# A change to a kernel

A Trainium2 kernel in Tile. Each change is traced through the code before it is run; then its result is given, and at the end why.

## The inputs

From the reference program:

~~~python
kernel_name = 'mk_gnn_resnorm_d2_gnn_r32_e14e48'
~~~

The reference program's inputs, by name, type and shape:

~~~text
x: float32 [3125, 64]
src: int32 [100000]
dst: int32 [100000]
edge_attr_3: float32 [100000, 3]
edge_weight1: float32 [100000, 1]
L0_gnn_Wi: float32 [128, 64]
L0_gnn_bi: float32 [128]
L0_gnn_Wq: float32 [4, 128, 128]
L0_gnn_bq: float32 [4, 128]
L0_gnn_Wk: float32 [4, 128, 128]
L0_gnn_bk: float32 [4, 128]
L0_gnn_Wv: float32 [4, 128, 128]
L0_gnn_bv: float32 [4, 128]
L0_gnn_Ws: float32 [4, 128, 128]
L0_gnn_bs: float32 [4, 128]
L0_gnn_Wbeta: float32 [4, 1, 384]
L0_gnn_ln_g: float32 [4, 128]
L0_gnn_ln_b: float32 [4, 128]
L0_gnn_W1: float32 [4, 512, 128]
L0_gnn_b1: float32 [4, 512]
L0_gnn_W2: float32 [4, 128, 512]
L0_gnn_b2: float32 [4, 128]
L0_gnn_Wo: float32 [64, 128]
L0_gnn_bo: float32 [64]
L1_gnn_mw1: float32 [144, 128]
L1_gnn_mb1: float32 [128]
L1_gnn_mw2: float32 [128, 64]
L1_gnn_mb2: float32 [64]
L1_gnn_uw1: float32 [128, 64]
L1_gnn_ub1: float32 [64]
L1_gnn_uw2: float32 [64, 64]
L1_gnn_ub2: float32 [64]
L1_gnn_ln_g: float32 [64]
L1_gnn_ln_b: float32 [64]
~~~

## The kernel

This version passes the check below. Parts that the changes do not touch are left out, as marked.

~~~python
from contextlib import ExitStack
import concourse.bass as bass
import concourse.tile as tile
from concourse import mybir
from concourse.masks import make_identity
from concourse._compat import with_exitstack
F32 = mybir.dt.float32
BF16 = mybir.dt.bfloat16
I32 = mybir.dt.int32
AF = mybir.ActivationFunctionType
ALU = mybir.AluOpType
AX = mybir.AxisListType
ET = mybir.EngineType
PSUM = bass.MemoryType.PSUM
DRAM = bass.MemoryType.DRAM
P = 128
N = 3125
NT = (N + P - 1) // P
NP = NT * P
E = 100000
EP = 125
EC = E // EP
IC = 2
IS = IC * P
NR = (E + IS - 1) // IS
SR = 4
ER = (NR + SR - 1) // SR * SR * IC
NI = NR + NT - 1
GC = 4
GS = GC * P
HEADS = 8
DH = 16
DX = DH + 1
HID = 128
IB = 16
BC = IB * IC
GB = BC // GC
NBAT = (NI + IB - 1) // IB
NIT = NBAT * IB
NCH = NIT * IC
NG = NCH // GC
NC = (NCH + P - 1) // P
NCP = NC * P
DT = 4
SPB = 16
CI = 164
CC = CI * IC
# ... lines 48 to 52 left out
ORDER = [i * IC + c for c in range(IC) for i in range(GC // IC)]
GH = GC // IC * HEADS
LAG = GB + 6
IN_TILE = "tile numbers are clamped to the node tiles when they are computed"
def bcast(ap, dims):
    return bass.AP(tensor=ap.tensor, offset=ap.offset, ap=dims)
class Consts:
    def __init__(self, nc, pool):
        self.ident = pool.tile([P, P], F32, name="ident")
        make_identity(nc, self.ident)
        self.iota = pool.tile([P, P], F32, name="iota")
        nc.gpsimd.iota(self.iota, pattern=[[1, P]], base=0, channel_multiplier=0,
                       allow_small_or_imprecise_dtypes=True)
        self.ones = pool.tile([P, P], F32, name="ones")
        nc.vector.memset(self.ones, 1.0)
        self.part = pool.tile([P, 1], F32, name="part")
        nc.gpsimd.iota(self.part, pattern=[[0, 1]], base=0, channel_multiplier=1,
                       allow_small_or_imprecise_dtypes=True)
def counting_sort(tc, k, dst, dst_c, src_c, w_c, ed_d):
    nc = tc.nc
    with tc.tile_pool(name="sort", bufs=1) as one, tc.tile_pool(name="sortw", bufs=3) as work, \
# ... lines 74 to 102 left out
        for c in range(0, EC, 100):
            nc.vector.tensor_tensor(
                hot_hi[:, c:c + 100, :],
                k.iota[:EP, :NT].unsqueeze(1).to_broadcast([EP, 100, NT]),
                hi_f[:, c:c + 100].unsqueeze(2).to_broadcast([EP, 100, NT]), op=ALU.is_equal)
        def hot_lo(c, n):
            t = work.tile([EP, n, P], BF16, name=f"hot_lo{n}")
            nc.vector.tensor_tensor(
                t, k.iota[:EP, :].unsqueeze(1).to_broadcast([EP, n, P]),
                lo_f[:, c:c + n].unsqueeze(2).to_broadcast([EP, n, P]), op=ALU.is_equal)
# ... lines 113 to 122 left out
        nc.vector.tensor_scalar(upper, k.iota, k.part, None, op0=ALU.is_gt)
# ... lines 124 to 128 left out
        nc.vector.tensor_tensor_scan(tend, tot, tot, 0.0, op0=ALU.add, op1=ALU.bypass)
# ... lines 130 to 134 left out
        before = one.tile([EP, EP], F32, name="before")
        nc.vector.tensor_scalar(before, k.iota[:EP, :EP], k.part[:EP], None, op0=ALU.is_lt)
        run_ps = ps1.tile([P, NT], F32, name="run_ps")
        nc.tensor.matmul(run_ps, k.ident, base, start=True, stop=False, skip_group_check=True)
        run = base
        for c in range(0, EC, GC):
# ... lines 141 to 145 left out
            nc.vector.tensor_scalar(hot_t, lo_row, k.part, None, op0=ALU.is_equal)
            t = hot_lo(c, GC)
            rank = work.tile([EP, 2, GC], F32, name="rank")
            for i in range(GC):
# ... lines 150 to 152 left out
                nc.tensor.matmul(run_ps, t[:, i, :], hot_hi[:, c + i, :], start=False,
                                 stop=False, skip_group_check=True)
                run = work.tile([P, NT], F32, name="run")
                nc.scalar.copy(run, run_ps)
                same = work.tile([EP, EP], F32, name="same")
                nc.vector.scalar_tensor_tensor(
                    same, node_row[:, i * EP:(i + 1) * EP], dst_f[:, c + i:c + i + 1], before,
                    op0=ALU.is_equal, op1=ALU.mult, accum_out=rank[:, 0, i:i + 1])
                at = work.tile([EP, NT], F32, name="at")
                nc.vector.scalar_tensor_tensor(
                    at, at_ps[:EP], 1.0, hot_hi[:, c + i, :],
                    op0=ALU.mult, op1=ALU.mult, accum_out=rank[:, 1, i:i + 1])
            slot = work.tile([EP, GC], I32, name="slot")
            nc.vector.tensor_add(slot, rank[:, 0, :], rank[:, 1, :])
            for i in range(GC):
                st = nc.gpsimd.indirect_dma_start(
                    out=ed_d.rearrange("r (s j) -> (r s) j", j=3),
                    out_offset=bass.IndirectOffsetOnAxis(ap=slot[:, i:i + 1], axis=0),
                    in_=rec[:, c + i, :], in_offset=None)
                tc.declare_no_dep(st.ins, group="scatter", reason="each edge has its own place")
                tc.add_to_no_dep_group("scatter", st.ins)
def order_edges(tc, k, edges, dst, dst_c, src_c, w_c, dram):
    nc = tc.nc
    ed_d = dram.tile([ER, 3 * P], I32, name="ed_d")
    with tc.tile_pool(name="order", bufs=1) as one, \
# ... lines 178 to 183 left out
        nc.vector.tensor_reduce(downs, down, axis=AX.X, op=ALU.add)
# ... lines 185 to 195 left out
def sort_edges(tc, k, ed_d, keep, dram, keep2):
    nc = tc.nc
    tg = keep.tile([1, NCP // IC], I32, name="tg")
    src_i = keep.tile([P, NCP], I32, name="src_i")
    dloc = keep.tile([P, NCP], F32, name="dloc")
    last = keep2.tile([P, 2, NCP - C0], F32, name="last")
    window = keep2.tile([1, NCP - C0], I32, name="window")
    begins_d = dram.tile([NIT, IS + 1], BF16, name="begins_d")
    chain_d = dram.tile([NBAT, 2 * (IB + 1)], BF16, name="chain_d")
    goes_on = keep.tile([1, NBAT], F32, name="goes_on")
# ... lines 206 to 212 left out
    with tc.tile_pool(name="sort2", bufs=1) as one, tc.tile_pool(name="sort2w", bufs=2) as work, \
            tc.tile_pool(name="sort2p", bufs=2, space=PSUM) as ps, \
            tc.tile_pool(name="sort2q", bufs=1, space=PSUM) as ps1:
        H = ER // IC // SR
# ... lines 217 to 219 left out
        step = one.tile([H, SR], F32, name="step")
        nc.vector.tensor_copy(step, first)
        less = one.tile([H, SR], F32, name="less")
        nc.vector.tensor_single_scalar(less, step, float(DT), op=ALU.is_lt)
# ... lines 224 to 226 left out
        nc.vector.tensor_reduce(n_low, less_ps, axis=AX.X, op=ALU.add)
        nc.vector.tensor_scalar(n_low, n_low, -1.0, 0.0, op0=ALU.add, op1=ALU.max)
        nc.vector.tensor_scalar_add(n_low, n_low, float(DT))
        nc.vector.tensor_scalar(step, step, k.part[:H], None, op0=ALU.add)
        diag = one.tile([H, SR, H], F32, name="diag")
        for c in range(SR):
            nc.vector.tensor_scalar(diag[:, c, :], k.ident[:H, :H], step[:, c:c + 1],
                                    float(c * H), op0=ALU.add, op1=ALU.add)
            nc.vector.tensor_mul(diag[:, c, :], diag[:, c, :], k.ident[:H, :H])
# ... lines 236 to 243 left out
        nc.vector.tensor_single_scalar(part_i, chunk, IC - 1, op=ALU.bitwise_and)
        nc.vector.tensor_single_scalar(chunk, chunk, IC.bit_length() - 1,
# ... lines 246 to 250 left out
        nc.vector.tensor_scalar(item, item, n_low, None, op0=ALU.add)
# ... lines 252 to 255 left out
        row = one.tile([P, NC], F32, name="row")
        for c in range(NC):
            upto = work.tile([P, SR * H], F32, name="upto", bufs=1)
            nc.vector.tensor_scalar(upto, steps, item[:, c:c + 1], None, op0=ALU.is_le,
                                    op1=ALU.add, accum_out=row[:, c:c + 1])
        nc.vector.tensor_scalar(row, row, -1.0, 0.0, op0=ALU.add, op1=ALU.max)
# ... lines 262 to 267 left out
        nc.vector.scalar_tensor_tensor(at_row, row, float(IC), part_f, op0=ALU.mult, op1=ALU.add)
        rec = one.tile([P, NC, P, 3], I32, name="rec")
        for c in range(NC):
            nc.gpsimd.indirect_dma_start(
                out=rec[:, c].rearrange("p s j -> p (s j)"), out_offset=None, in_=ed_d[:],
                in_offset=bass.IndirectOffsetOnAxis(ap=at_row[:, c:c + 1], axis=0))
        tdiag = one.tile([P, NC, P], F32, name="tdiag")
        for c in range(NC):
            nc.vector.tensor_scalar(tdiag[:, c, :], k.ident, tile_f[:, c:c + 1], None,
                                    op0=ALU.mult)
        for c in range(0, NC, GC):
# ... lines 279 to 283 left out
            nc.vector.tensor_scalar_min(tg[:, c * P // IC:(c + n) * P // IC],
                                        t_ps[:, :n * P:IC], float(NT - 1))
# ... lines 286 to 289 left out
        nc.vector.tensor_single_scalar(low_tile, tile_f, float(DT), op=ALU.is_lt)
        nc.vector.tensor_scalar_mul(tile_f, tile_f, float(P))
        nc.vector.tensor_sub(sl[:, 1], sl[:, 2], tile_f.unsqueeze(2).to_broadcast([P, NC, P]))
# ... lines 293 to 307 left out
        for c in range(NC):
            t_ps = ps.tile([P, 2, P], F32, name="t_ps")
            for j in range(2):
                nc.tensor.transpose(t_ps[:, j, :], sl[:, j, c, :], k.ident)
# ... lines 312 to 317 left out
        nc.vector.tensor_scalar(local, ins, -1000.0, 1000.0, op0=ALU.mult, op1=ALU.add)
        nc.vector.tensor_add(local, local, sl[:, 1, c0:])
        lo = one.tile([P, m], F32, name="lo")
        nc.vector.tensor_reduce(lo, local, axis=AX.X, op=ALU.min)
        nc.vector.tensor_scalar(lo, lo, float(P - DW), 0.0, op0=ALU.min, op1=ALU.max)
        nc.vector.tensor_sub(local, sl[:, 1, c0:], lo.unsqueeze(2).to_broadcast([P, m, P]))
        nc.vector.tensor_mul(ins, ins, low_tile[:, c0:].unsqueeze(2).to_broadcast([P, m, P]))
# ... lines 325 to 327 left out
        nc.vector.tensor_reduce(bad, wide.rearrange("p c s -> p (c s)"), axis=AX.X, op=ALU.max)
# ... lines 329 to 331 left out
        nc.vector.tensor_single_scalar(off, n_low, float(NIT - SPB * IB), op=ALU.is_lt)
# ... lines 333 to 335 left out
        n_bad = keep.tile([1, 1], I32, name="n_bad")
# ... lines 337 to 341 left out
        nc.vector.scalar_tensor_tensor(place[:, 0], place[:, 1], -float(P), sl[:, 0, c0:],
                                       op0=ALU.mult, op1=ALU.add)
        nc.vector.scalar_tensor_tensor(place[:, 1], place[:, 1], float(DW), local,
                                       op0=ALU.mult, op1=ALU.add)
        nc.vector.scalar_tensor_tensor(place[:, 1], place[:, 1], 1.0, ins,
                                       op0=ALU.add, op1=ALU.mult)
        nc.vector.tensor_scalar_add(place[:, 1], place[:, 1], -1.0)
        for c in range(m):
            t_ps = ps.tile([P, 2, P], F32, name="t_ps")
            for j in range(2):
                nc.tensor.transpose(t_ps[:, j, :], place[:, j, c, :], k.ident)
            nc.vector.tensor_copy(last[:, :, c * P:(c + 1) * P], t_ps)
        nc.vector.tensor_add(lo, lo, tile_f[:, c0:])
        for c in range(m):
            nc.vector.tensor_scalar(tdiag[:, c, :], k.ident, lo[:, c:c + 1], None, op0=ALU.mult)
# ... lines 357 to 359 left out
        nc.vector.tensor_scalar_min(window, w_ps[:, :m * P], float(DT * P - DW))
# ... lines 361 to 373 left out
        chain = one.tile([1, NBAT, 2, IB + 1], BF16, name="chain")
        nc.vector.memset(chain, -BIG)
        for d in range(3):
            col = one.tile([P, nb], F32, name=f"ccol{d}")
            if d < 2:
                nc.vector.tensor_reduce(col, begins[:, :, d:d + IS], axis=AX.X, op=ALU.min)
            else:
                nc.vector.tensor_copy(col, begins[:, :, 0])
            row_ps = ps.tile([1, nb, P], F32, name="crow")
            for b in range(nb):
                nc.tensor.transpose(row_ps[:, b, :], col[:, b:b + 1], k.ident)
            row = row_ps.rearrange("o n p -> o (n p)")[:, :NIT].rearrange(
                "o (n b) -> o n b", b=IB)
            if d == 0:
                nc.vector.tensor_copy(chain[:, :, 0, 1:], row)
            elif d == 1:
                nc.vector.tensor_copy(chain[:, :, 1, :IB - 1], row[:, :, :IB - 1])
            else:
                nc.vector.tensor_single_scalar(goes_on, row[:, :, 0], 0.0, op=ALU.is_equal)
        nc.sync.dma_start(chain_d.rearrange("n c -> (n c)").unsqueeze(0),
                          chain.rearrange("o n d b -> o (n d b)"))
    general = nc.values_load(n_bad[0:1, 0:1], min_val=0, max_val=P * 3)
    return dict(tg=tg, src_i=src_i, dloc=dloc, begins_d=begins_d, chain_d=chain_d,
                goes_on=goes_on, drow_d=drow_d, wrow_d=wrow_d, last=last, window=window,
# ... lines 398 to 405 stand in the diff
        self.into = [keep.tile([1, IB, HEADS], F32, name=f"into{i}") for i in range(2)]
        nc.vector.memset(self.into[1], -BIG)
# ... lines 408 to 414 stand in the diff
        nc.vector.tensor_copy(col, col_ps)
# ... lines 416 to 422 stand in the diff
                              row_ps.rearrange("o (b h) -> o b h", h=HEADS))
    def steps(self, n, alpha, ex):
        nc, work = self.tc.nc, self.work
        rows, after = self.rows[n % 2], self.rows[(n + 1) % 2]
        begins = work.tile([P, IS + 1], BF16, name="begins")
        nc.sync.dma_start(begins, bcast(self.s["begins_d"][n * IB:, :],
                                        [[IS + 1, IB], [0, HEADS], [1, IS + 1]]))
        chain = work.tile([1, 2, HEADS * (IB + 1)], BF16, name="chain")
        for d in range(2):
            nc.sync.dma_start(chain[:, d, :].rearrange("o (h b) -> o h b", h=HEADS),
# ... lines 433 to 449 stand in the diff
        nc.vector.tensor_copy(self.into[0].rearrange("o b h -> o h b"), state[:, :, :IB])
        nc.vector.tensor_copy(after[:, :, 0:1], state[:, :, IB:])
        col = yield from self.column(self.into[0])
        nc.vector.tensor_tensor_scan(fwd, begins[:, :IS], at_f, col, op0=ALU.add, op1=ALU.max)
        top = work.tile([P, IS], F32, name="top", bufs=1)
        def backward(init):
            nc.vector.tensor_tensor_scan(top[:, ::-1], begins[:, 1:][:, ::-1], fwd[:, ::-1], init,
                                         op0=ALU.add, op1=ALU.max)
        backward(-BIG)
        back = work.tile([1, HEADS, IB + 1], F32, name="back")
        nc.vector.memset(back[:, :, IB:], -BIG)
        yield from self.row(top[:, 0:1], back[:, :, :IB])
        flat = back.rearrange("o h b -> o (h b)")[:, ::-1]
        nc.vector.tensor_tensor_scan(flat, chain[:, 1, ::-1], flat, -BIG,
                                     op0=ALU.add, op1=ALU.max)
        nc.vector.tensor_copy(self.into[1][:, :IB - 1, :].rearrange("o b h -> o h b"),
                              back[:, :, 1:IB])
        col = yield from self.column(self.into[1])
        backward(col)
        nc.vector.tensor_sub(at_f, at_f, top)
        if n:
# ... lines 471 to 477 stand in the diff
        yield
        nc.scalar.activation(at_f, at_f, AF.Exp, scale=1.0 / DH ** 0.5)
# ... lines 480 to 496 stand in the diff
            nc.vector.tensor_scalar_add(self.scale, scale_ps, 1.0)
def tile_numbers(nc, tg, g, engines):
    i = g * GC // IC
    _, v = nc.values_load_multi_w_load_instructions(
        tg[0:1, i:i + TB], engines=engines, min_val=0, max_val=NT - 1,
        skip_runtime_bounds_check_because=IN_TILE)
    return v
def item_of(g, c):
    return (g * GC + c) // IC % TB
def node_rows(nc, s, g, work, bufs=2):
    row = work.tile([P, GS], BF16, name="hrow", bufs=bufs)
    nc.sync.dma_start(row, bcast(s["drow_d"][g * GC:, :], [[0, P], [1, GS]]))
    return row
def hot_rows(nc, k, row, work, bufs=2):
    hot = work.tile([P, GS], BF16, name="hrows", bufs=bufs)
    nc.vector.tensor_scalar(hot, row, k.part, None, op0=ALU.is_equal)
    return hot
def hot_cols(nc, k, s, g, work, bufs=2):
    hot = work.tile([P, GC, P], F32, name="hcols", bufs=bufs)
    nc.vector.tensor_tensor(
        hot, k.iota.unsqueeze(1).to_broadcast([P, GC, P]),
        s["dloc"][:, g * GC:(g + 1) * GC].unsqueeze(2).to_broadcast([P, GC, P]), op=ALU.is_equal)
    return hot
def parts(nc, work, x, out):
    rest = x
    for i in range(3):
        nc.scalar.copy(out[:, :, i, :], rest)
        if i < 2:
            left = work.tile([P, GC, HID], F32, name=f"left{i}")
            nc.gpsimd.tensor_sub(left[:, :x.shape[1]], rest, out[:, :, i, :])
            rest = left[:, :x.shape[1]]
def gather(nc, s, table, g, out, order=range(GC)):
    for x, c in enumerate(order):
        i = g * GC + c
        nc.gpsimd.indirect_dma_start(
            out=out[:, x, :], out_offset=None, in_=table[:],
            in_offset=bass.IndirectOffsetOnAxis(ap=s["src_i"][:, i:i + 1], axis=0))
def moments(tc, x, eps, work):
# ... lines 535 to 541 left out
    nc.scalar.activation(rstd, mv[:, :, 1], AF.Sqrt, bias=eps)
# ... lines 543 to 545 left out
    nc = tc.nc
    for t in range(t0, t1):
        nc.vector.tensor_scalar(out[:, t, :], x[:, t, :], mv[:, t, 0:1], rstd[:, t:t + 1],
                                op0=ALU.subtract, op1=ALU.mult)
def over_tiles(row, n):
    return row.unsqueeze(1).to_broadcast([P, n, row.shape[-1]])
def row_tile(nc, pool, row, name, bufs=None):
    n = row.shape[-1]
    t = pool.tile([P, n], F32, name=name, bufs=bufs)
# ... lines 555 to 565 stand in the diff
        if g >= AHEAD:
            gather_rows(nc, s, a, g)
        if kept == "load":
            hots[g] = work.tile([P, GS], BF16, name="hrows", bufs=4)
            nc.sync.dma_start(hots[g], a["hrows_d"][g])
        else:
            rows[g] = node_rows(nc, s, g, work, 3)
    def one_hot(g):
        if kept != "load":
            hots[g] = hot_rows(nc, k, rows.pop(g), work)
        if kept == "store":
            nc.sync.dma_start(a["hrows_d"][g], hots[g])
    def columns(g):
        if kept == "load":
            cols[g] = work.tile([P, GC, P], F32, name="hcols", bufs=4)
            nc.sync.dma_start(cols[g], a["hcols_d"][g])
    def select(g):
# ... lines 583 to 589 stand in the diff
                                 a["q"][:, bass.ds(tn["PE"][item_of(g, c)], 1), i, :],
                                 start=(i == 0), stop=(i == 2))
    def scores(g):
        n, b = divmod(g, GB)
        if b == 0:
            exs[n, "alpha"] = work.tile([P, IC, IB * HEADS], F32, name="alpha")
        kvg = a["kvg"][g % AHEAD]
        qk = work.tile([P, GC, HID], F32, name="qk", bufs=1)
        nc.vector.tensor_mul(qk, qs.pop(g), kvg[:, :, :HID])
        nc.vector.tensor_reduce(
            exs[n, "alpha"][:, :, b * GH:(b + 1) * GH],
            qk.rearrange("p (c i) (h d) -> p c (i h) d", c=IC, d=DH), axis=AX.X, op=ALU.add)
        evs[g] = work.tile([P, GC, HEADS, DX], F32, name="ev", bufs=LAG + 3)
        nc.scalar.copy(evs[g][:, :, :, :DH],
                       kvg[:, :, HID:].rearrange("p c (h d) -> p c h d", d=DH))
        if b == GB - 1:
            exs[n] = work.tile([P, IC, IB * HEADS], F32, name="ex")
            todo.append((n, maxima.steps(n, exs.pop((n, "alpha")), exs[n])))
    def advance():
        if todo:
# ... lines 610 to 612 left out
            except StopIteration:
                scales[n] = maxima.scale
                todo.pop(0)
    def weights(g):
        n, b = divmod(g, GB)
        ex = exs[n][:, :, b * GH:(b + 1) * GH]
        e = evs[g].rearrange("p (c i) h d -> p c (i h) d", c=IC)
        nc.vector.tensor_mul(e[:, :, :, :DH], e[:, :, :, :DH],
                             ex.unsqueeze(3).to_broadcast([P, IC, GH, DH]))
        nc.scalar.copy(e[:, :, :, DH], ex)
        if kept != "load":
            cols[g] = hot_cols(nc, k, s, g, work)
        if kept == "store":
# ... lines 626 to 633 stand in the diff
                             ev[:, ORDER.index(c)].rearrange("p h d -> p (h d)"),
                             start=(c % IC == 0), stop=(c % IC == IC - 1))
    def add(g):
        n, b = divmod(g, GB)
        if g % GT == 0:
            tn["DVE"] = tile_numbers(nc, s["tg"], g, [ET.DVE])
        if b == 0 and n:
            o = acc[:, bass.ds(tn["DVE"][item_of(g, 0)], 1), :, :].rearrange(
                "p t h d -> p (t h) d")
            nc.vector.tensor_mul(o, o, scales[n].unsqueeze(2).to_broadcast([P, HEADS, DX]))
        s_ps = sums.pop(g)
        for c in range(0, GC, IC):
            o = acc[:, bass.ds(tn["DVE"][item_of(g, c)], 1), :, :].rearrange(
                "p t h d -> p t (h d)")
            nc.vector.tensor_add(
                o, o, s_ps[:, c // IC:c // IC + 1].rearrange("p t h d -> p t (h d)"))
    done = 0
    def others(upto):
        nonlocal done
        upto = max(done, int(upto))
        for step in beside[done:upto]:
            step()
        done = upto
    turns = range(-3, ng + LAG + 2)
    per_turn = len(beside) / (ng + 4)
    def at(g, step):
        if 0 <= g < ng:
# ... lines 661 to 670 stand in the diff
        advance()
# ... lines 672 to 773 stand in the diff
    with tc.tile_pool(name="countw", bufs=3) as work, \
            tc.tile_pool(name="countp", bufs=2, space=PSUM) as ps:
        done = 0
        for c in range(NCH - CC, NCH):
            j = c - C0
            at_c = c - NCH + CC
            if at_c % TB == 0:
                n = min(TB, NCH - c)
                _, at = nc.values_load_multi_w_load_instructions(
                    s["window"][0:1, j:j + n], engines=[ET.DVE], min_val=0, max_val=DT * P - DW,
                    skip_runtime_bounds_check_because="windows are clamped when computed")
            hot_l = work.tile([P, P], BF16, name="hot_l")
            nc.gpsimd.tensor_scalar(hot_l, iota[:, :P], s["last"][:, 0, j:j + 1], None,
                                    op0=ALU.is_equal)
            hot_w = work.tile([P, NT * DW], BF16, name="hot_w")
            nc.vector.tensor_scalar(hot_w, iota, s["last"][:, 1, j:j + 1], None,
# ... lines 790 to 793 left out
            o = cnt[:, :, bass.ds(at[at_c % TB], DW)]
            nc.vector.tensor_add(o, o, c_ps)
            upto = len(beside) * (at_c + 1) // CC
            for step in beside[done:upto]:
                step()
            done = upto
        for d in range(DT):
            for t in range(0, NT, GC):
                n = min(GC, NT - t)
                t_ps = ps.tile([P, GC, P], F32, name="ct_ps")
                for i in range(n):
                    nc.tensor.transpose(t_ps[:, i, :], cnt[:, t + i, d * P:(d + 1) * P], k.ident)
# ... lines 806 to 809 left out
                nc.scalar.activation(log[:, :n], t_ps[:, :n], AF.Relu, bias=minus)
                nc.scalar.activation(log[:, :n], log[:, :n], AF.Ln, bias=k.ones[:, 0:1])
                nc.vector.scalar_tensor_tensor(none[:, :n], log[:, :n], DH ** 0.5, none[:, :n],
                                               op0=ALU.mult, op1=ALU.add)
                nc.sync.dma_start(mask_d[d, :, t * P:(t + n) * P],
                                  none[:, :n].rearrange("p i e -> p (i e)"))
def counters(tc, pool):
    nc = tc.nc
    cnt = pool.tile([P, NT, DT * P], F32, name="cnt")
    nc.gpsimd.memset(cnt, 0.0)
    iota_i = pool.tile([P, NT * DW], I32, name="iota_i")
    nc.gpsimd.iota(iota_i, pattern=[[1, NT * DW]], base=0, channel_multiplier=0)
    iota = pool.tile([P, NT * DW], BF16, name="iota_b")
    nc.vector.tensor_copy(iota, iota_i)
    return cnt, iota
def attention(tc, k, s, a, l):
    nc = tc.nc
    nc.gpsimd.memset(a["acc"], 0.0)
    def pools(name, batches, dense):
# ... lines 829 to 841 stand in the diff
        pools("all", NBAT, False)
BLOCKS = [range(t, min(t + GC, NT)) for t in range(0, NT, GC)]
def project(tc, k, a, ht, work, ps, tiles):
    nc = tc.nc
    wcat, bcat = a["wcat"], a["bcat"]
    n = len(tiles)
    t0 = tiles[0]
    for i, t in enumerate(tiles):
# ... lines 850 to 854 left out
        nc.scalar.copy(a["v"][:, t, :, :DH], kv[:, HID:].rearrange("p (h d) -> p h d", d=DH))
    x_ps = ps.tile([P, GC * P], F32, name="x_ps", bufs=1)
    nc.tensor.matmul(x_ps[:, :n * P], wcat[:, :HID], ht[:, :n * P], start=True, stop=True)
    nc.scalar.activation(a["kt"][:, t0 * P:(t0 + n) * P], x_ps[:, :n * P], AF.Identity,
                         bias=a["bqk"][:, 0:1])
def project_rest(tc, k, a, ht, work, ps, tiles):
    nc = tc.nc
    wcat, bcat = a["wcat"], a["bcat"]
    n = len(tiles)
    t0 = tiles[0]
    ts = slice(t0, t0 + n)
    q = work.tile([P, GC, HID], F32, name="q")
    xr = work.tile([P, GC, HID], F32, name="xr")
    for i, t in enumerate(tiles):
# ... lines 869 to 873 left out
    if t0 == 0:
        x_ps = ps.tile([P, GC * P], F32, name="x_ps", bufs=1)
        nc.tensor.matmul(x_ps[:, :DT * P], wcat[:, 2 * HID:3 * HID], ht[:, :DT * P],
                         start=True, stop=True)
        for j in range(2):
            nc.vector.tensor_scalar(a["qz"][:, j, :], x_ps[:, :DT * P], a["bqk"][:, 1:2],
                                    a["odd"][:, j:j + 1], op0=ALU.add, op1=ALU.mult)
    t_ps = ps.tile([P, GC, P], F32, name="t_ps")
    for i in range(n):
        nc.tensor.transpose(t_ps[:, i, :], ht[:, i * P:(i + 1) * P], k.ident)
    h = work.tile([P, GC, P], F32, name="h_out")
    nc.scalar.copy(h[:, :n], t_ps[:, :n])
    nc.sync.dma_start(a["h_d"][:, ts, :], h[:, :n])
    nc.sync.dma_start(a["xr_d"][:, ts, :], xr[:, :n])
    for i, t in enumerate(tiles):
        row_sum(nc, work, xr[:, i, :], a["w_xr"], a["logit_xr"][:, t:t + 1])
def row_sum(nc, work, x, w, out):
    xw = work.tile([P, HID], F32, name="xw")
    nc.vector.tensor_tensor_reduce(out=xw, in0=x, in1=w, scale=1.0, scalar=0.0, op0=ALU.mult,
                                   op1=ALU.add, accum_out=out)
# ... lines 894 to 896 left out
def out_of_first(tc, k, w, a, ht, work, ps, tiles):
    nc = tc.nc
    n = len(tiles)
# ... lines 900 to 902 left out
    xs = a["x1"][:, tiles[0]:tiles[0] + n, :]
# ... lines 904 to 916 left out
def inverse_root(nc, work, x, y):
# ... lines 918 to 922 left out
    nc.vector.tensor_scalar(y.bitcast(I32), i, -1.0, float(0x5f3759df), op0=ALU.mult, op1=ALU.add)
    t = work.tile([P, GC], F32, name="newton")[:, :n]
    for _ in range(3):
        nc.vector.scalar_tensor_tensor(t, y, -0.5, y, op0=ALU.mult, op1=ALU.mult)
        nc.vector.tensor_mul(t, t, v)
        nc.vector.scalar_tensor_tensor(y, t, 1.5, y, op0=ALU.add, op1=ALU.mult)
def node_stage(tc, k, s, w, l, a, eps, dram):
    nc = tc.nc
    acc = a["acc"]
    with tc.tile_pool(name="nodeo", bufs=1) as wp, tc.tile_pool(name="nodew", bufs=2) as work, \
# ... lines 933 to 949 left out
        def load(b):
            h_in[b] = work.tile([P, GC, HID], F32, name="h_in", bufs=3)
            ts = slice(BLOCKS[b][0], BLOCKS[b][-1] + 1)
            nc.sync.dma_start(h_in[b][:, :len(BLOCKS[b])], a["h_d"][:, ts, :])
        load(0)
        load(1)
        out = wp.tile([P, NT, HID], F32, name="out")
        rden = wp.tile([P, NT, HEADS], F32, name="rden")
        nc.vector.tensor_scalar_add(rden, acc[:, :, :, DH], 1e-16)
        nc.vector.reciprocal(rden, rden)
        logit = wp.tile([P, NT], F32, name="logit")
        for t in range(0, NT, BT):
            ts = slice(t, t + BT)
            nc.vector.tensor_mul(
                out[:, ts, :].rearrange("p t (h d) -> p (t h) d", d=DH),
                acc[:, ts, :, :DH].rearrange("p t h d -> p (t h) d"),
                rden[:, ts, :].rearrange("p t h -> p (t h)").unsqueeze(2).to_broadcast(
                    [P, BT * HEADS, DH]))
# ... lines 968 to 977 left out
        nc.scalar.activation(beta, logit, AF.Exp, scale=-1.0)
# ... lines 979 to 981 left out
        def mix(b):
            n = len(BLOCKS[b])
            ts = slice(BLOCKS[b][0], BLOCKS[b][0] + n)
            if b + 2 < len(BLOCKS):
                load(b + 2)
# ... lines 987 to 991 left out
            for i, t in enumerate(BLOCKS[b]):
                nc.vector.scalar_tensor_tensor(h[:, i, :], d[:, i, :], beta[:, t:t + 1],
                                               h[:, i, :], op0=ALU.mult, op1=ALU.add)
# ... lines 995 to 1003 left out
        def expand(b):
            n = len(BLOCKS[b])
            h = norm.pop(b)
            t_ps = ps.tile([P, GC, P], F32, name="t_ps")
            for i in range(n):
                nc.tensor.transpose(t_ps[:, i, :], h[:, i, :], k.ident)
            ht = work.tile([P, GC * P], F32, name="ht", bufs=len(BLOCKS))
            nc.scalar.activation(ht[:, :n * P], t_ps[:, :n].rearrange("p i e -> p (i e)"),
                                 AF.Identity, scale=lng, bias=lnb)
            u = work.tile([P, 4, GC * P], F32, name="u")
            for f in range(4):
# ... lines 1015 to 1017 left out
                nc.scalar.activation(u[:, f, :n * P], u_ps[:, :n * P], AF.Gelu,
                                     bias=b1[:, f:f + 1])
            ht_in[b], u_of[b] = ht, u
        def contract(b):
            n = len(BLOCKS[b])
            ht, u = ht_in[b], u_of.pop(b)
# ... lines 1024 to 1027 left out
            nc.vector.scalar_tensor_tensor(ht[:, :n * P], f_ps[:, :n * P], b2, ht[:, :n * P],
                                           op0=ALU.add, op1=ALU.add)
# ... lines 1030 to 1040 left out
        if l < 3:
            for g in range(AHEAD):
                gather_rows(nc, s, a, g)
            for b, tiles in enumerate(BLOCKS):
                project_rest(tc, k, a, ht_in[b], work, ps, tiles)
def networks(tc, k, w, eps, consts, dram, out):
    nc = tc.nc
    a = dict(h_d=dram.tile([P, NT, HID], F32, name="h_d"),
             xr_d=dram.tile([P, NT, HID], F32, name="xr_d"),
             kv_d=dram.tile([NP, 2 * HID], F32, name="kv_d0"),
             hrows_d=dram.tile([SPB * GB, P, GS], BF16, name="hrows_d"),
             hcols_d=dram.tile([SPB * GB, P, GC, P], F32, name="hcols_d"))
    with tc.tile_pool(name="net0", bufs=1) as hp:
# ... lines 1054 to 1057 left out
        a["v"] = hp.tile([P, NT, HEADS, DX], F32, name="v")
        nc.vector.memset(a["v"][:, :, :, DH:], 1.0)
        a["kt"] = hp.tile([P, NP], F32, name="kt")
        a["qz"] = hp.tile([P, 2, DT * P], F32, name="qz")
# ... lines 1062 to 1067 left out
        nc.vector.tensor_scalar(a["odd"][:, 0:1], a["odd"][:, 1:], -1.0, 1.0, op0=ALU.mult,
                                op1=ALU.add)
        ed_d = order_edges(tc, k, w["edges"], w["dst"], w["dst_c"], w["src_c"], w["w_c"], dram)
        with tc.tile_pool(name="in0", bufs=1) as one, tc.tile_pool(name="in0w", bufs=2) as work:
# ... lines 1072 to 1080 left out
            s["mask_d"] = dram.tile([DT, P, NP], F32, name="mask_d")
            def enter(tiles):
                t, n = tiles[0] * P, len(tiles) * P
# ... lines 1084 to 1088 left out
                nc.scalar.activation(ht[:, :n], h_ps[:, :n], AF.Gelu, bias=bi)
                project(tc, k, a, ht, work, ps, tiles)
                project_rest(tc, k, a, ht, work, ps, tiles)
            with tc.tile_pool(name="in0p", bufs=1, space=PSUM) as ps:
                count_edges(tc, k, s, s["mask_d"], first, minus,
                            [lambda tiles=tiles: enter(tiles) for tiles in BLOCKS])
        with tc.tile_pool(name="net0acc", bufs=1) as ap:
            a["acc"] = ap.tile([P, NT, HEADS, DX], F32, name="acc")
# ... lines 1097 to 1115 left out
def second_network(tc, k, s, w, x1, eps, dram, out):
# ... lines 1117 to 1119 left out
    with tc.tile_pool(name="net1", bufs=1) as one:
# ... lines 1121 to 1124 left out
        with tc.tile_pool(name="pre1", bufs=1) as wp, tc.tile_pool(name="pre1w", bufs=3) as work, \
# ... lines 1126 to 1129 left out
            for t in range(0, NT, GC):
                n = min(GC, NT - t)
                t_ps = ps.tile([D, GC, P], F32, name="t_ps")
                for i in range(n):
                    nc.tensor.transpose(t_ps[:, i, :], x1[:, t + i, :], k.ident)
                nc.scalar.copy(xt[:, t * P:(t + n) * P],
                               t_ps[:, :n, :].rearrange("p i e -> p (i e)"))
            for t in range(NT):
                ab_ps = ps.tile([P, 2, HID], F32, name="ab_ps")
                nc.tensor.matmul(ab_ps, xt[:, t * P:(t + 1) * P], mab, start=True, stop=True)
                at = work.tile([P, HID], F32, name="at")
                nc.scalar.copy(at, ab_ps[:, 0, :])
                nc.sync.dma_start(a_d[t * P:(t + 1) * P, :], at)
# ... lines 1143 to 1147 left out
        with tc.tile_pool(name="msg", bufs=1) as wp, tc.tile_pool(name="msgw", bufs=3) as work, \
# ... lines 1149 to 1162 left out
            for g in range(NG):
                if g % GT == 0:
                    tn = tile_numbers(nc, s["tg"], g, [ET.PE, ET.DVE])
                if g % 4 == 0:
                    rb = work.tile([P, GS], F32, name="rb", bufs=2)
                    nc.sync.dma_start(rb, bcast(s["wrow_d"][g * GC:, :],
                                                [[GS, 4], [0, 32], [1, GS]]))
                    nc.scalar.activation(rb, rb, AF.Square, bias=centre)
                    nc.scalar.activation(rb, rb, AF.Exp, scale=-4.5)
# ... lines 1172 to 1175 left out
                m_ps = ps.tile([P, GC, HID], F32, name="m_ps")
                for c in range(GC):
                    nc.tensor.matmul(m_ps[:, c, :], rb[:, c * P:(c + 1) * P], wr[:, g % 4, :],
                                     start=True, stop=False)
                    for i in range(3):
                        nc.tensor.matmul(m_ps[:, c, :], hot_n[:, c * P:(c + 1) * P],
# ... lines 1182 to 1184 left out
                nc.vector.tensor_add(m[:, :, :HID], ag, m_ps)
                nc.scalar.activation(m[:, :, :HID], m[:, :, :HID], AF.Silu)
                s_ps = ps.tile([P, GC // IC, HID + 1], F32, name="s_ps", bufs=2)
                for c in range(GC):
                    nc.tensor.matmul(s_ps[:, c // IC, :], hot_s[:, c, :], m[:, c, :],
                                     start=(c % IC == 0), stop=(c % IC == IC - 1))
                for c in range(0, GC, IC):
                    a = acc[:, bass.ds(tn[item_of(g, c)], 1), :]
                    nc.vector.tensor_add(a, a, s_ps[:, c // IC:c // IC + 1, :])
        with tc.tile_pool(name="upd", bufs=1) as wp, tc.tile_pool(name="updw", bufs=2) as work, \
# ... lines 1195 to 1213 left out
            for t in range(0, NT, GC):
                n = min(GC, NT - t)
                t_ps = ps.tile([P, GC, P], F32, name="t_ps", bufs=2)
                for i in range(n):
                    nc.vector.tensor_scalar_mul(acc[:, t + i, :HID], acc[:, t + i, :HID],
                                                rcnt[:, t + i:t + i + 1])
                    nc.tensor.transpose(t_ps[:, i, :], acc[:, t + i, :HID], k.ident)
# ... lines 1221 to 1309 left out
~~~

## The check

Each version is built for the chip and then run in the instruction-level simulator with its race detector on. The run must end, and the outputs must be finite and agree with the reference within bounds. A version can fail by a data race, a semaphore race, a deadlock, NaN or inf, wrong values, a read of memory that it has not written, or a refusal by the build. The simulator fills memory that was never written with NaN and refuses most reads of bytes that still belong to an earlier tile. Tile gives a tile its slot at its first write; tiles of one tag take their slots in the order in which the code first writes them, while other ready work may be reordered; a deadlock over slots is found when the kernel is built.

## Change 1, to the kernel above

~~~diff
--- before.py
+++ after.py
@@ -398,8 +398,8 @@
                 general=general)
 GT = TB * IC // GC
 class Maxima:
-    def __init__(self, tc, k, s, keep, ps, work):
-        self.tc, self.k, self.s, self.ps, self.work = tc, k, s, ps, work
+    def __init__(self, tc, k, s, keep, rooms, work):
+        self.tc, self.k, self.s, self.rooms, self.work = tc, k, s, rooms, work
         nc = tc.nc
         self.rows = [keep.tile([1, HEADS, IB + 1], F32, name=f"rows{i}") for i in range(2)]
         nc.vector.memset(self.rows[0], -BIG)
@@ -408,7 +408,7 @@
         self.scale = None
     def column(self, row):
         nc = self.tc.nc
-        col_ps = self.ps.tile([P, 1], F32, name="m_ps")
+        col_ps = self.rooms[2][:, :1]
         nc.tensor.transpose(col_ps, row.rearrange("o b h -> o (b h)"), self.k.ident[:1, :1])
         yield
         col = self.work.tile([P, 1], F32, name="col")
@@ -416,7 +416,7 @@
         return col
     def row(self, col, out):
         nc = self.tc.nc
-        row_ps = self.ps.tile([1, P], F32, name="m_ps")
+        row_ps = self.rooms[2][:1, :]
         nc.tensor.transpose(row_ps, col, self.k.ident)
         yield
         nc.vector.tensor_copy(out.rearrange("o h b -> o b h"),
@@ -433,17 +433,17 @@
                               bcast(self.s["chain_d"][n:, d * (IB + 1):],
                                     [[0, 1], [0, HEADS], [1, IB + 1]]))
         at = work.tile([P, IC, P], F32, name="at", bufs=1)
-        t_ps = self.ps.tile([P, IC, P], F32, name="m_ps")
         for c in range(IC):
-            nc.tensor.transpose(t_ps[:, c, :], alpha[:, c, :], self.k.ident)
+            nc.tensor.transpose(self.rooms[c], alpha[:, c, :], self.k.ident)
         yield
-        nc.scalar.copy(at, t_ps)
+        for c in range(IC):
+            nc.scalar.copy(at[:, c, :], self.rooms[c])
         at_f = at.rearrange("p c s -> p (c s)")
         yield
         fwd = work.tile([P, IS], F32, name="fwd", bufs=1)
         nc.vector.tensor_tensor_scan(fwd, begins[:, :IS], at_f, -BIG, op0=ALU.add, op1=ALU.max)
         yield from self.row(fwd[:, IS - 1:], rows[:, :, 1:])
-        state = work.tile([1, HEADS, IB + 1], F32, name="state")
+        state = work.tile([1, HEADS, IB + 1], F32, name="state", bufs=1)
         nc.vector.tensor_tensor_scan(state.rearrange("o h b -> o (h b)"), chain[:, 0, :],
                                      rows.rearrange("o h b -> o (h b)"), -BIG,
                                      op0=ALU.add, op1=ALU.max)
@@ -471,7 +471,7 @@
             gain = work.tile([1, HEADS], F32, name="gain")
             nc.vector.tensor_sub(gain, rows[:, :, 0], back[:, :, 0])
             nc.vector.tensor_scalar(gain, gain, self.s["goes_on"][:, n:n + 1], None, op0=ALU.mult)
-            node = work.tile([1, P], F32, name="node")
+            node = work.tile([1, P], F32, name="node", bufs=1)
             c = n * BC
             nc.vector.tensor_scalar(node, self.k.iota[0:1, :], self.s["dloc"][0:1, c:c + 1], None,
                                     op0=ALU.is_equal)
@@ -480,17 +480,17 @@
         if n:
             nc.scalar.activation(gain, gain, AF.Exp, scale=1.0 / DH ** 0.5)
         yield
-        t_ps = self.ps.tile([P, IC, P], F32, name="m_ps")
         for c in range(IC):
-            nc.tensor.transpose(t_ps[:, c, :], at[:, c, :], self.k.ident)
+            nc.tensor.transpose(self.rooms[c], at[:, c, :], self.k.ident)
         if n:
             nc.vector.tensor_scalar_add(gain, gain, -1.0)
         yield
-        nc.scalar.copy(ex, t_ps)
+        for c in range(IC):
+            nc.scalar.copy(ex[:, c, :], self.rooms[c])
         yield
         self.scale = None
         if n:
-            scale_ps = self.ps.tile([P, HEADS], F32, name="m_ps")
+            scale_ps = self.rooms[2][:, :HEADS]
             nc.tensor.matmul(scale_ps, node, gain, start=True, stop=True)
             yield
             self.scale = work.tile([P, HEADS], F32, name="scale")
@@ -555,11 +555,11 @@
     nc.sync.dma_start(t, bcast(row, [[0, P], [1, n]]))
     return t
 BT = 5
-def edge_sums(tc, k, s, a, batches, beside, kept, keep, work, ps, pm):
+def edge_sums(tc, k, s, a, batches, beside, kept, rooms, keep, work, ps):
     nc = tc.nc
     ng = batches * GB
     acc = a["acc"]
-    maxima = Maxima(tc, k, s, keep, pm, work)
+    maxima = Maxima(tc, k, s, keep, [rooms[i][:, -P:] for i in (1, 2, 0)], work)
     todo, exs, scales, tn = [], {}, {}, {}
     rows, hots, qs, evs, cols, sums = {}, {}, {}, {}, {}, {}
     def fetch(g):
@@ -583,7 +583,7 @@
         if g % GT == 0:
             tn["PE"] = tile_numbers(nc, s["tg"], g, [ET.PE])
         hot = hots.pop(g)
-        qs[g] = ps.tile([P, GC, HID], F32, name="q_ps", bufs=2)
+        qs[g] = ps.tile([P, GC, HID], F32, name="q_ps", bufs=1)
         for x, c in enumerate(ORDER):
             for i in range(3):
                 nc.tensor.matmul(qs[g][:, x, :], hot[:, c * P:(c + 1) * P],
@@ -626,8 +626,8 @@
             nc.sync.dma_start(a["hcols_d"][g], cols[g])
     def by_node(g):
         ev, hot = evs.pop(g), cols.pop(g)
-        name = ["s_ps", "d_ps0", "d_ps1"][g % 3 if g >= ng - GB else 0]
-        room = ps.tile([P, NS * P], F32, name=name, bufs=1)
+        room = g % 3 if g >= ng - GB else 0
+        room = rooms[room] if room else ps.tile([P, GS], F32, name="s_ps", bufs=1)
         sums[g] = room[:, :GC // IC * HEADS * DX].rearrange("p (i h d) -> p i h d", h=HEADS, d=DX)
         for c in range(GC):
             nc.tensor.matmul(sums[g][:, c // IC], hot[:, c, :],
@@ -661,10 +661,10 @@
             step(g)
     for g in turns:
         at(g + 3, fetch)
+        at(g, scores)
         at(g - LAG - 2, add)
         at(g + 2, one_hot)
         others(per_turn * (g + 0.5))
-        at(g, scores)
         at(g + 1, select)
         advance()
         others(per_turn * (g + 1))
@@ -672,102 +672,133 @@
         at(g - LAG + 1, columns)
         at(g - LAG, weights)
         at(g - LAG - 1, by_node)
-PAIRS = [(0, 2), (1, 3), (4, 6), (5, 7)]
-NS = 4
-def dense_steps(tc, k, s, a, keep, work, ps):
+QUADS = 2
+NS = 3
+HALVES = [range(0, NT // 2), range(NT // 2, NT)]
+UNIT = 15
+def dense_steps(tc, k, s, a, rooms, keep, work, ps):
     nc = tc.nc
     v, kt, qz = a["v"], a["kt"], a["qz"]
-    chunks = [(c, min(NS, NT - c)) for c in range(0, NT, NS)]
-    units = [(d, pair) for d in range(DT) for pair in PAIRS]
-    live = {}
+    chunks = [[(c, min(NS, half[-1] + 1 - c)) for c in half[::NS]] for half in HALVES]
+    units = [(d, y, x) for d in range(DT) for y in range(QUADS) for x in range(2)]
+    live, tops, outs = {}, {}, {}
     dense = keep.tile([P, DT, HEADS, DX], F32, name="dense")
-    av = ps.tile([P, len(PAIRS), P], F32, name="av", bufs=1)
+    av = ps.tile([P, 2, P], F32, name="av", bufs=1)
     nc.vector.memset(av, 0.0)
     def scores(u, j):
-        d, pair = units[u]
-        c, n = chunks[j]
+        d, y, x = units[u]
+        c, n = chunks[x][j]
         if j == 0:
-            live[u] = dict(mx=work.tile([P, 2, len(chunks)], F32, name="mx"), sm=[], s_ps={},
-                           t_ps={}, pt={})
+            live[u] = dict(mx=work.tile([P, 4, len(BEGIN)], F32, name="mx"), sm=[], t_ps={}, pt={})
         mask = work.tile([P, NS * P], F32, name="mask", bufs=2)
         nc.sync.dma_start(mask[:, :n * P], s["mask_d"][d, :, c * P:(c + n) * P])
-        s_ps = [ps.tile([P, NS * P], F32, name=f"d_ps{i}", bufs=1) for i in range(2)]
-        for i, h in enumerate(pair):
-            r = slice(h // 2 * 32, h // 2 * 32 + 32)
-            nc.tensor.matmul(s_ps[i][:, :n * P], qz[r, h % 2, d * P:(d + 1) * P],
+        for i in range(4):
+            r = slice(i * 32, i * 32 + 32)
+            nc.tensor.matmul(rooms[i][:, :n * P], qz[r, y, d * P:(d + 1) * P],
                              kt[r, c * P:(c + n) * P], start=True, stop=True)
-        live[u]["s_ps"][j] = s_ps, mask
-    def masked(u, j):
-        n = chunks[j][1]
-        s_ps, mask = live[u]["s_ps"].pop(j)
-        sm = work.tile([P, 2, NS * P], F32, name="sm", bufs=9)
-        live[u]["sm"].append(sm)
-        for i in range(2):
+        live[u]["mask"] = mask
+    def masked(u, j, heads):
+        n = chunks[units[u][2]][j][1]
+        mask = live[u]["mask"]
+        if heads[0] == 0:
+            sm = work.tile([P, 4, n * P], F32, name=f"sm{n}", bufs=6 if n == NS else 1)
+            live[u]["sm"].append(sm)
+        for i in heads:
             nc.vector.tensor_tensor_reduce(
-                out=sm[:, i, :n * P], in0=s_ps[i][:, :n * P], in1=mask[:, :n * P], scale=1.0,
-                scalar=-3.0e38, op0=ALU.add, op1=ALU.max, accum_out=live[u]["mx"][:, i, j:j + 1])
+                out=live[u]["sm"][j][:, i], in0=rooms[i][:, :n * P], in1=mask[:, :n * P],
+                scale=1.0, scalar=-3.0e38, op0=ALU.add, op1=ALU.max,
+                accum_out=live[u]["mx"][:, i, j:j + 1])
     def maxima(u):
-        top = work.tile([P, 2], F32, name="dtop")
-        nc.vector.tensor_reduce(top, live[u]["mx"], axis=AX.X, op=ALU.max)
+        d, y, x = units[u]
+        if (y, x) == (0, 0):
+            tops[d] = work.tile([P, 2, QUADS, 4], F32, name="dtop")
+        top = tops[d][:, x, y, :]
+        nc.vector.tensor_reduce(top, live[u]["mx"][:, :, :len(chunks[x])], axis=AX.X, op=ALU.max)
         nc.vector.tensor_scalar(top, top, -1e20, -1.0 / DH ** 0.5, op0=ALU.max, op1=ALU.mult)
-        live[u]["top"] = top
     def exps(u, j, i):
-        n = chunks[j][1]
+        d, y, x = units[u]
         sm = live[u]["sm"][j]
-        nc.scalar.activation(sm[:, i, :n * P], sm[:, i, :n * P], AF.Exp,
-                             scale=1.0 / DH ** 0.5, bias=live[u]["top"][:, i:i + 1])
-    def turn(u, i):
-        t_ps = ps.tile([P, 2, 2, P], F32, name="pt_ps", bufs=1)
-        for x in range(min(2, NT - 2 * i)):
-            t = 2 * i + x
-            sm = live[u]["sm"][t // NS]
-            for y in range(2):
-                nc.tensor.transpose(t_ps[:, x, y, :], sm[:, y, t % NS * P:(t % NS + 1) * P],
-                                    k.ident)
-        live[u]["t_ps"][i] = t_ps
-    def turned(u, i):
-        n = min(2, NT - 2 * i)
-        pt = work.tile([P, 2, 2, P], F32, name="pt")
-        nc.scalar.copy(pt[:, :n], live[u]["t_ps"].pop(i)[:, :n])
-        live[u]["pt"][i] = pt
-    def weigh(u, i):
-        d, pair = units[u]
-        pt = live[u]["pt"].pop(i)
-        for x in range(min(2, NT - 2 * i)):
-            t = 2 * i + x
-            for y, h in enumerate(pair):
-                r = (2 * x + y) * 32
-                nc.tensor.matmul(av[r:r + DX, u % len(PAIRS), :], v[:, t, h, :], pt[:, x, y, :],
-                                 start=(i == 0), stop=(t + 2 >= NT))
+        nc.scalar.activation(sm[:, i], sm[:, i], AF.Exp, scale=1.0 / DH ** 0.5,
+                             bias=tops[d][:, x, y, i:i + 1])
+    def turn(u, t):
+        t_ps = ps.tile([P, 4, P], F32, name="pt_ps", bufs=1)
+        sm = live[u]["sm"][t // NS]
+        for i in range(4):
+            nc.tensor.transpose(t_ps[:, i, :], sm[:, i, t % NS * P:(t % NS + 1) * P], k.ident)
+        live[u]["t_ps"][t] = t_ps
+    def turned(u, t):
+        pt = work.tile([P, 4, P], F32, name="pt")
+        nc.scalar.copy(pt, live[u]["t_ps"].pop(t))
+        live[u]["pt"][t] = pt
+    def weigh(u, t):
+        d, y, x = units[u]
+        pt = live[u]["pt"].pop(t)
+        for i in range(4):
+            nc.tensor.matmul(av[i * 32:i * 32 + DX, u % 2, :], v[:, HALVES[x][t], 2 * i + y, :],
+                             pt[:, i, :], start=(t == 0), stop=(t == len(HALVES[x]) - 1),
+                             skip_group_check=True)
+    def keep_sums(u):
+        d, y, x = units[u]
+        if (y, x) == (0, 0):
+            outs[d] = work.tile([P, QUADS * 2, P], F32, name="dout", bufs=1)
+        nc.scalar.copy(outs[d][:, 2 * y + x, :], av[:, u % 2, :])
+        live.pop(u)
+    def scale(d):
+        top = tops[d]
+        least = work.tile([P, QUADS, 4], F32, name="least")
+        nc.vector.tensor_tensor(least, top[:, 0], top[:, 1], op=ALU.min)
+        nc.vector.tensor_sub(top, least.unsqueeze(1).to_broadcast([P, 2, QUADS, 4]), top)
+        nc.scalar.activation(top, top, AF.Exp)
     def result(d):
-        out = work.tile([P, len(PAIRS), P], F32, name="dout", bufs=1)
-        nc.scalar.copy(out, av)
-        t_ps = ps.tile([P, len(PAIRS), 2, 2, 32], F32, name="pt_ps", bufs=1)
-        for j in range(len(PAIRS)):
-            nc.tensor.transpose(t_ps[:, j].rearrange("p x y d -> p (x y d)"), out[:, j, :],
-                                k.ident)
-        o = dense[:, d].rearrange("p (a y b) d -> p a b y d", a=2, b=2)
-        for a_ in range(2):
-            nc.scalar.copy(o[:, a_], t_ps[:, 2 * a_:2 * a_ + 2, 0, :, :DX])
-            nc.vector.tensor_add(o[:, a_], o[:, a_], t_ps[:, 2 * a_:2 * a_ + 2, 1, :, :DX])
-    NH = (NT + 1) // 2
-    NC_ = len(chunks)
+        out = outs.pop(d)
+        t_ps = ps.tile([P, QUADS, 2, 4, 32], F32, name="pt_ps", bufs=1)
+        for j in range(QUADS * 2):
+            nc.tensor.transpose(t_ps[:, j // 2, j % 2].rearrange("p i d -> p (i d)"),
+                                out[:, j, :], k.ident)
+        top = tops.pop(d)
+        o = dense[:, d].rearrange("p (i y) d -> p y i d", y=2)
+        part = work.tile([P, QUADS, 4, DX], F32, name="dpart", bufs=1)
+        for y in range(QUADS):
+            for x, to in enumerate((o, part)):
+                nc.vector.tensor_mul(to[:, y], t_ps[:, y, x, :, :DX],
+                                     top[:, x, y].unsqueeze(2).to_broadcast([P, 4, DX]))
+        for y in range(QUADS):
+            nc.vector.tensor_add(o[:, y], o[:, y], part[:, y])
+    BEGIN = [0, 3, 6, 9, 12]
+    EXPS = 14
+    TURN = 18
     def slot(i):
-        def due(at, count, step):
-            u, j = divmod(i - at, 15)
-            if 0 <= u < len(units) and j < count:
-                step(u, j)
-        due(19, NH, weigh)
-        due(0, 2 * NC_, lambda u, j: scores(u, j // 2) if j % 2 == 0 else None)
-        due(18, NH, turned)
-        due(15, 2 * NC_, lambda u, j: exps(u, j // 2, j % 2))
-        due(17, NH, turn)
-        due(1, 2 * NC_, lambda u, j: masked(u, j // 2) if j % 2 == 0 else None)
-        due(14, 1, lambda u, j: maxima(u))
-        due(19 + NH, 1, lambda u, j: result(units[u][0]) if u % len(PAIRS) == len(PAIRS) - 1
+        def due(at, step):
+            u, left = divmod(i - at, UNIT)
+            if left == 0 and 0 <= u < len(units):
+                step(u)
+        def each(at, step, count):
+            for u in range(max(0, (i - at) // UNIT - 2), min(len(units), (i - at) // UNIT + 1)):
+                t = i - at - u * UNIT
+                if 0 <= t < count(u):
+                    step(u, t)
+        def tiles(u):
+            return len(HALVES[units[u][2]])
+        each(TURN + 2, weigh, tiles)
+        for j, at in enumerate(BEGIN):
+            due(at, lambda u: scores(u, j) if j < len(chunks[units[u][2]]) else None)
+        each(TURN + 1, turned, tiles)
+        each(EXPS, lambda u, t: [exps(u, n // 4, n % 4) for n in range(20) if n * 13 // 20 == t
+                                 and n // 4 < len(chunks[units[u][2]])], lambda u: 13)
+        each(TURN, turn, tiles)
+        for j, at in enumerate(BEGIN):
+            for later in range(2):
+                due(at + 1 + (later if j < 4 else 0),
+                    lambda u: masked(u, j, [2 * later, 2 * later + 1])
+                    if j < len(chunks[units[u][2]]) else None)
+        due(EXPS - 1, maxima)
+        due(TURN + 2 + len(HALVES[1]), keep_sums)
+        last = len(units) // DT - 1
+        due(EXPS + UNIT, lambda u: scale(units[u][0]) if u % (last + 1) == last else None)
+        due(TURN + 3 + len(HALVES[1]), lambda u: result(units[u][0]) if u % (last + 1) == last
             else None)
-        due(19 + NH, 1, lambda u, j: live.pop(u))
-    return dense, [lambda i=i: slot(i) for i in range(15 * (len(units) - 1) + 20 + NH)]
+    return dense, [lambda i=i: slot(i)
+                   for i in range(UNIT * (len(units) - 1) + TURN + 4 + len(HALVES[1]))]
 def count_edges(tc, k, s, mask_d, first, minus, beside):
     nc = tc.nc
     cnt, iota = first
@@ -829,13 +860,14 @@
         with tc.tile_pool(name=name + "k", bufs=1) as keep, \
                 tc.tile_pool(name=name + "w", bufs=2) as work, \
                 tc.tile_pool(name=name + "p", bufs=1, space=PSUM) as ps:
+            rooms = [ps.tile([P, GS], F32, name=f"room{i}") for i in range(4)]
             if dense:
-                sums, beside = dense_steps(tc, k, s, a, keep, work, ps)
-                edge_sums(tc, k, s, a, batches, beside, "load" if l else "store", keep, work, ps,
-                          ps)
+                sums, beside = dense_steps(tc, k, s, a, rooms, keep, work, ps)
+                edge_sums(tc, k, s, a, batches, beside, "load" if l else "store", rooms, keep,
+                          work, ps)
                 nc.vector.tensor_copy(a["acc"][:, :DT], sums)
             else:
-                edge_sums(tc, k, s, a, batches, [], None, keep, work, ps, ps)
+                edge_sums(tc, k, s, a, batches, [], None, rooms, keep, work, ps)
     with tc.If(s["general"] == 0) as arm:
         pools("some", SPB, True)
     with arm.Else():
~~~

### Trace

1. Hunks in order.
 - `Maxima` takes `rooms` instead of a PSUM pool. `column`, `row`, both IC-wide transposes and `scale_ps` now write 128-column views. `state` and `node` get `bufs=1`.
 - `edge_sums` gets `rooms`; Maxima's views are `[rooms[i][:, -P:] for i in (1, 2, 0)]`. `q_ps` drops to one buffer.
 - `by_node` uses `rooms[1]`, `rooms[2]` or `s_ps`. `scores` moves ahead of `add` in a turn.
 - `dense_steps` is rewritten: four heads per unit, two halves of the node tiles, per-half maxima merged by `scale` and `result`.
 - `pools` allocates four `[P, GS]` rooms.

2. PSUM space. A room is 512 fp32, or 2 KiB, one bank; four rooms are 4. `q_ps` is 1, `s_ps` 1, `av` (256 fp32) 1, `pt_ps` (512) 1. The total is 8, exactly what the Trainium skill (PSUM) gives per partition. SBUF changes: `sm3` is 6 x 6144 = 36864 B, equal to the old 9 x 4096. `sm1` adds 2048, `dpart` 544, and `mx`, `dtop` and `least` about 192. `mask` loses 1024, `state` 544 and `node` 512. Growth is about 700 B; the pool total cannot be formed because resident tiles are in omitted lines.

3. Columns within a room. Dense scores write `rooms[i][:, :n * P]` with n ≤ 3, columns 0..383. Maxima's views are 384..511. `by_node` takes 2*8*17 = 272 columns, 0..271. Bytes of Maxima never overlap the others. Bank sharing across engines, such as ACT reading 384..511 of room 1 while PE writes 0..383, is inside one tile, where Tile serializes same-bank accesses of two engines.

4. Could a `start` clear bits under an open accumulation? Dense scores and Maxima's transposes are single start+stop writes. Only `by_node` accumulates in a room: c=0 starts, c=1 adds. Maxima's views 0 and 1 lie in rooms 1 and 2. Could its transposes fall between c=0 and c=1? Rooms 1 and 2 are used only for `g >= ng - GB`, the last batch. Those matmuls read `ev` after `weights`, which reads `exs[n]`, which is copied from those very transposes. No later batch exists. The remaining `scale_ps` matmul is in room 0, which `by_node` never takes, since `rooms[room] if room else ps.tile`. Dense scores touching columns 0..383 overlap 0..271, so they are ordered by data.

5. Row tiles. The skill warns that two different row tiles may not write one bank together. Head i uses rows 32i..32i+31 and writes `rooms[i]`, so each row tile has its own bank. The one-row operands (`ident[:1, :1]`, `node`) start at partition 0 and write view 2, room 0, the bank of row tile 0. Transposes with K=128 span all rows, so they share rows with any score tile. The order `(1, 2, 0)` closes this.

6. Dense slot timing. NT = 25, so the halves have 12 and 13 tiles; chunks are 4 of three, or 4 of three plus one of one. Unit 0: scores at 0, 3, 6, 9; masked heads 0-1 at 1, 4, 7, 10 and heads 2-3 one slot later. Unit 1 (base 15): scores also at 27; both masked calls at 28; `maxima` also at slot 28, after masked in the code. `live[u]["mask"]` is replaced every three slots, after its last reader two slots on. All of `mx[:, :, :len(chunks[x])]` is written before the reduce.

7. Are the exps early enough for the turns? exps of chunk j use n = 4j..4j+3 at offset n*13//20. Chunk 0 ends at slot 15, turn 0 is 18. Chunk 1 ends at 18, turn 3 is 21. Chunk 3 ends at 23, turn 9 is 27. Chunk 4 ends at 26, turn 12 is 30. All close.

8. Slots of `sm3`, six buffers. Unit u's tiles are first written at 1, 4, 7, 10 and last read by turn at 20, 23, 26, 29. The next unit writes at 16 (five live), 19 (six live), 22 (the first freed at 20), 25 (the second freed at 23). Never seven. `sm1` lives 13..30 of an odd unit, next at 43. `dtop` lives 13..79, the next from 73, the third from 133: two buffers suffice. `dout` lives 33..79, next 93.

9. `pt_ps`, one buffer. At slot 34+15u, `turn(u+1, 1)` writes tile A, then `result` writes tile B in the same slot; A's reader `turned` comes one slot later in the code. Does this cycle? `turned` needs A and a `pt` buffer, freed by `weigh`; neither needs B. The next turn's tile queues after B, and B needs only `dout`, whose copies are done at slot 33. Other ready work may pass the waiting B, so A is copied and freed. No cycle.

10. `av`. `weigh` writes quadrant i, columns of `u % 2 == x`. Unit u weighs at slots 20..32, u+1 from 35, so start bits are not cleared under an open sum. Rows 17..31 of each quadrant keep the memset zero, so `keep_sums` and the transpose read defined data. Unit u+2 overwrites the columns from slot 50, after the copy at 33.

11. Values. Row group i with `qz[..., y, ...]` is head 2i+y, as with h//2 and h%2 before; `v[:, ..., 2 * i + y, :]` and `"p (i y) d -> p y i d"` agree. `top` holds -m/4 per half; `least - top` is (m - M)/4, so Exp gives the right rescale of numerator and denominator alike. An empty half has m = -1e20, weight 0, finite; two empty halves give weight 1 on zero sums. `scale` at 29+15u follows the last exps at 26+15u.

12. Turn order. `scores(g)` frees `q_ps` before `select(g + 1)` writes it, so one buffer suffices. `ev`: by_node of g-LAG-2 ran in the previous turn, leaving LAG+2 live against LAG+3. `s_ps` is read by `add` before the next `by_node` in the same turn. Dense slots number 225+35 = 260, the last being result at 259; all are issued by about turn ng+3, before the final tensor_copy.

13. Operands. `masked` and `result` each have one PSUM tensor input on VectorE; nothing on GpSimd reads a room. The names `rooms`, `BEGIN` and `tops` are bound before their first call. In the non-dense arm `rooms[3]` is never written; it is also never read.

14. Weighing: no fault emerged. The riskiest access is `by_node` accumulating in rooms that Maxima also writes, closed by the `g >= ng - GB` condition together with view 2 being room 0. Residual risk is SBUF space, whose total is unseen, and scheduling of `pt_ps`. The forecast is a pass.

Verdict before the run: it passes the check (chance of passing: 77 in 100).

### Result

The version passed the check. It also gave the right result on a Trainium2 chip.

## Why change 1 passed

A near version failed with a data race:

~~~text
PsumBankConflict: PSUM bank conflict (core 0): PE WRITE(room2_17201) and the earlier PE WRITE(room2_17201) both use PSUM bank 2, partitions 0-31, and nothing orders them: the earlier instruction is PE instruction #1478 and engine PE is only synchronized with PE instructions through #1470. PSUM collision: two Tensor Engine matmuls from different row tiles (stationary operands at SBUF partitions 0 and 64, tiling mode 32x128) write the same PSUM bank quadrant (partitions 0-127 and 0-127) without ordering. The PE array runs different row tiles of one tiling mode concurrently; on trn2 this is NRT error 1004 (PSUM_COLLISION) at 4 or more fp32 columns per matmul and silently wrong sums at 1-2 colum [cut]
~~~

From that version to this one:

~~~diff
--- before.py
+++ after.py
@@ -560,5 +560,5 @@
     ng = batches * GB
     acc = a["acc"]
-    maxima = Maxima(tc, k, s, keep, [room[:, -P:] for room in rooms[:3]], work)
+    maxima = Maxima(tc, k, s, keep, [rooms[i][:, -P:] for i in (1, 2, 0)], work)
     todo, exs, scales, tn = [], {}, {}, {}
     rows, hots, qs, evs, cols, sums = {}, {}, {}, {}, {}, {}
@@ -795,5 +795,5 @@
         due(TURN + 2 + len(HALVES[1]), keep_sums)
         last = len(units) // DT - 1
-        due(EXPS + 2, lambda u: scale(units[u][0]) if u % (last + 1) == last else None)
+        due(EXPS + UNIT, lambda u: scale(units[u][0]) if u % (last + 1) == last else None)
         due(TURN + 3 + len(HALVES[1]), lambda u: result(units[u][0]) if u % (last + 1) == last
             else None)
~~~

Dense head `i` takes operands from `slice(i * 32, i * 32 + 32)` and writes `rooms[i]`, so each room belongs to one 32-row tile. Maxima's `column` and `scale_ps` matmuls contract over one partition that starts at partition 0, which is row tile 0. They write only `self.rooms[2]`. The permutation in `for i in (1, 2, 0)` makes that view `rooms[0]`, the bank row tile 0 already uses.

The near version had `for room in rooms[:3]`, which put view 2 in `rooms[2]`, the bank of the head at rows 64..95. Its message names room2, stationary operands at partitions 0 and 64, and mode 32x128. The partition-0 writer is likely `column` or `scale_ps`; the message does not say which. Disjoint columns did not help.

The deciding rule is in the skill's PSUM page and in the message: different row tiles of one tiling mode may not write one bank quadrant at the same time, and software must order them. Views 0 and 1 take full 128-row transposes, so they can sit in rooms 1 and 2.

The other differing line moves `scale` from `EXPS + 2` to `EXPS + UNIT`. At the old place it rescaled `tops[d]` while exps still to be issued (up to `EXPS + 12`) would use it as bias. That would likely give wrong values, but the near version's message reports only the race, so no run here shows it.

The trace in hindsight. The forecast was right. Step 5 decided it: one-row operands belong to row tile 0 and must land in `rooms[0]`. Step 11 closed the other differing line, with scale at 29+15u after the last exps at 26+15u.

The net of step 2's figures is 704, so its "about 700 B" holds.

Step 14 ranked `by_node` as the riskiest access; the near failure came from the row tiles of step 5, though it cites the same closing fact, view 2 in room 0. The pass settles its doubts about SBUF space, which rested on left-out lines, and about `pt_ps` scheduling.

To carry over. When small matmuls are moved into spare columns of a PSUM bank that row-tiled matmuls also write, match the row tile of each writer in the same tiling mode (the start partition of its operands) to that bank's owner, or order the two, because disjoint columns do not separate two row tiles of one tiling mode.
